# A change to a kernel

A Trainium2 kernel in Tile for eight cores. Each change is traced through the code before it is run; then its result is given, and at the end why.

## The inputs

From the reference program:

~~~python
kernel_name = 'mk_adj_preln_d2_adj_r2_c40eba'
_drawn_inputs = setup_float32
def setup_float32(seed: int=0):
    np.random.seed(seed)
    _w = jnp.asarray
    def _rec_inputs():
        import jax
        import jax.numpy as jnp
        _gk = jax.random.key(0)
        x = -0.0002037 + 1 * jax.random.normal(jax.random.fold_in(_gk, 1), (5000, 128), jnp.float32)
        _a = jax.random.bernoulli(jax.random.fold_in(_gk, 2), 0.0032, (5000, 5000))
        _af = _a.astype(jnp.float32)
        adj = _af
        return (x, adj)
    x, adj = _rec_inputs()
    def _L0_gnn_setup():
        import jax, jax.numpy as jnp
        import numpy as np
        N = 5000
        F = 128
        C = 16
        AL = 0.1
        EPS = 1e-12
        key = jax.random.key(0)
        k1, k2, k3, k4 = jax.random.split(key, 4)
        A = (jax.random.uniform(k1, (N, N)) > 0.99).astype(jnp.float32)
        x = jax.random.normal(k2, (N, F), dtype=jnp.float32)
        h0 = jax.random.normal(k3, (N, F), dtype=jnp.float32)
        labels = jax.random.randint(k4, (N,), 0, C)
        y = jax.nn.one_hot(labels, C, dtype=jnp.float32)
        return {'input': x, 'A': A, 'h0': h0, 'y': y}
    _L0_gnn_all = _L0_gnn_setup()
    _L0_gnn_in = {k: v for k, v in _L0_gnn_all.items() if k in ('h0', 'y')}
    del _L0_gnn_all
    def _L1_gnn_setup():
        import jax, jax.numpy as jnp
        import numpy as np
        N = 4096
        D = 128
        ALPHA = 0.2
        NEG_INF = -9000000000000000.0
        key = jax.random.key(0)
        k1, k2, k3, k4, k5, k6 = jax.random.split(key, 6)
        inputs = jax.random.normal(k1, (N, D), dtype=jnp.float32)
        adj = (jax.random.uniform(k2, (N, N)) < 32.0 / N).astype(jnp.float32)
        adj = jnp.maximum(adj, jnp.eye(N, dtype=jnp.float32))
        cmt_weight = jax.random.uniform(k3, (N, 1), dtype=jnp.float32)
        W = jax.random.normal(k4, (D, D), dtype=jnp.float32) * (1.0 / np.sqrt(D))
        a1 = jax.random.normal(k5, (D, 1), dtype=jnp.float32) * 0.1
        a2 = jax.random.normal(k6, (D, 1), dtype=jnp.float32) * 0.1
        return {'inputs': inputs, 'adj': adj, 'cmt_weight': cmt_weight, 'W': W, 'a1': a1, 'a2': a2}
    _L1_gnn_all = _L1_gnn_setup()
    _L1_gnn_in = {k: v for k, v in _L1_gnn_all.items() if k in ('cmt_weight', 'W', 'a1', 'a2')}
    del _L1_gnn_all
    return {'x': x, 'adj': adj, 'L0_gnn_h0': _L0_gnn_in['h0'], 'L0_gnn_y': _L0_gnn_in['y'], 'L1_gnn_cmt_weight': _L1_gnn_in['cmt_weight'], 'L1_gnn_W': _L1_gnn_in['W'], 'L1_gnn_a1': _L1_gnn_in['a1'], 'L1_gnn_a2': _L1_gnn_in['a2']}
def setup_float32(seed=0):
    import zlib
    import numpy as np
    out = dict(_drawn_inputs(seed))
    spreads = {}
    factors = {'L1_gnn_a1': 3.676}
    for name, (base, spread) in spreads.items():
        noise = np.random.default_rng([zlib.crc32(name.encode()), seed]).standard_normal(out[name].shape)
        drawn = base * np.exp(spread * noise) if base else spread * noise
        out[name] = jnp.asarray(drawn.astype(out[name].dtype))
    for name, factor in factors.items():
        out[name] = (out[name] * factor).astype(out[name].dtype)
    return out
def setup_inputs():
    return {k: jnp.asarray(v).astype(jnp.bfloat16) for k, v in setup_float32(0).items()}
~~~

## The kernel

This version passes the check below.

~~~python
import math
from contextlib import ExitStack
import concourse.bass as bass
from concourse import mybir
from concourse.masks import make_identity
AF = mybir.ActivationFunctionType
ALU = mybir.AluOpType
AX = mybir.AxisListType
BF = mybir.dt.bfloat16
F32 = mybir.dt.float32
U16 = mybir.dt.uint16
ET = mybir.EngineType
N, D, C = 5000, 128, 16
NT, NB, P = 40, 5, 128
NR = 8
TAIL = N - P
DUP = NT * P - N
PW = 136
HW_ = PW // 2
F0 = 40.0
RMAX = math.exp(0.8 * F0)
EPS = 1e-5
TINY = 1e-30
RW = 64
E1 = 3
def input_shard_spec():
    return {}
def kernel(tc, ins, outs):
    nc = tc.nc
    V, S, G, T = nc.vector, nc.scalar, nc.gpsimd, nc.tensor
    x, adj, h0, y = ins["x"], ins["adj"], ins["L0_gnn_h0"], ins["L0_gnn_y"]
    W, a1, a2 = ins["L1_gnn_W"], ins["L1_gnn_a1"], ins["L1_gnn_a2"]
    out = outs[0]
    pid = nc.partition_id()
    base4 = nc.s_assert_within(pid * 640 + 4 * P - (pid // 7) * DUP, 0, TAIL,
                               skip_runtime_bounds_check_because="4480 + 512 - 120 is the largest value, at pid 7")
    def row0(b):
        return pid * 640 + b * P if b < 4 else base4
    with (
        tc.sbuf_pool(name="cst", bufs=1) as cst,
        tc.sbuf_pool(name="big", bufs=1) as big,
        tc.sbuf_pool(name="sml", bufs=2) as sml,
        tc.tile_pool(name="drm", bufs=1, space=bass.MemoryType.DRAM) as drm,
        tc.psum_pool(name="pst", bufs=1) as pst,
        ExitStack() as late,
        ExitStack() as early,
    ):
        xs = big.tile([P, NB, D], BF, name="xs")
        hown = cst.tile([P, NB, D], BF, name="hown")
        at = big.tile([P, NB, NT, P], BF, name="at")
        ph1 = early.enter_context(tc.sbuf_pool(name="ph1", bufs=1))
        h = ph1.tile([P, NT, D], BF, name="h")
        attn = cst.tile([P, NB, P], BF, name="attn")
        yt = cst.tile([P, NT, 32], BF, name="yt")
        wn = cst.tile([P, D], BF, name="wn")
        av = cst.tile([P, 2], BF, name="av")
        h0s = cst.tile([P, NB, D], BF, name="h0s")
        V.memset(yt[:], 0.0)
        nc.sync.dma_start(out=xs[:, 0:4, :], in_=x[bass.ds(row0(0), 4 * P), :].rearrange("(b p) f -> p b f", p=P))
        nc.sync.dma_start(out=xs[:, 4, :], in_=x[bass.ds(row0(4), P), :])
        nc.scalar.dma_start(out=yt[:, 0:NT - 1, 0:C], in_=y[0:(NT - 1) * P, :].rearrange("(t p) c -> p t c", p=P))
        nc.scalar.dma_start(out=yt[:, NT - 1, 0:C], in_=y[TAIL:N, :])
        G.dma_start(out=wn[:], in_=W[:, :])
        G.dma_start(out=av[:, 0:1], in_=a2[:, :])
        G.dma_start(out=av[:, 1:2], in_=a1[:, :])
        S.preload_act_table_set("natural_log_exp_and_others")
        def load_at(b, lo, hi):
            nc.sync.dma_start_transpose(out=at[:, b, lo:hi, :], in_=adj[bass.ds(row0(b), P), lo * P:hi * P])
        load_at(0, 0, NT - 1)
        nc.sync.dma_start(out=attn[:, 0:4, :], in_=adj[bass.ds(row0(0), 4 * P), TAIL:N].rearrange("(b p) f -> p b f", p=P))
        nc.sync.dma_start(out=attn[:, 4, :], in_=adj[bass.ds(row0(4), P), TAIL:N])
        nc.sync.dma_start(out=h0s[:, 0:4, :], in_=h0[bass.ds(row0(0), 4 * P), :].rearrange("(b p) f -> p b f", p=P))
        nc.sync.dma_start(out=h0s[:, 4, :], in_=h0[bass.ds(row0(4), P), :])
        ident = cst.tile([P, P], BF, name="ident")
        tn = cst.tile([P, P], BF, name="tn")
        V.memset(tn[:], TINY * N / P)
        onesb = cst.tile([P, P], BF, name="onesb")
        V.memset(onesb[:], 1.0)
        epst = cst.tile([P, 1], F32, name="epst")
        V.memset(epst[:], EPS)
        negone = cst.tile([P, 1], F32, name="negone")
        V.memset(negone[:], -1.0)
        val = cst.tile([P, NT], BF, name="val")
        V.memset(val[:], 1.0)
        V.memset(val[0:DUP, NT - 1:NT], 0.0)
        vlast = cst.tile([P, RW], BF, name="vlast")
        V.memset(vlast[:], 1.0)
        V.memset(vlast[0:DUP, :], 0.0)
        vown = cst.tile([P, NB], F32, name="vown")
        V.tensor_copy(out=vown[:], in_=val[:, bass.ds(pid * NB, NB)])
        y4 = cst.tile([P, 10, P], BF, name="y4")
        own4 = cst.tile([P, NB, P], BF, name="own4")
        wcat = cst.tile([P, D + 2], BF, name="wcat")
        xh = cst.tile([P, NB, D], F32, name="xh")
        x1 = cst.tile([P, NB, D], F32, name="x1")
        x1p = cst.tile([P, NB, D], F32, name="x1p")
        x1d = drm.tile([NB * P, D], F32, name="x1d")
        payf = [cst.tile([P, n, HW_], F32, name=f"payf{k}") for k, n in enumerate((E1, NB - E1))]
        every = [big.tile([P, NR, n, HW_], F32, name=f"every{k}") for k, n in enumerate((E1, NB - E1))]
        for t in payf:
            V.memset(t[:], 0.0)
        rrow = cst.tile([P, NB, P], BF, name="rrow")
        fin = [cst.tile([P, n, D], BF, name=f"fin{k}") for k, n in enumerate((3, 2))]
        free = at[:].rearrange("p b t i -> p (b t i)")
        gath = [free[:, 0:3072].rearrange("p (r b f) -> p r b f", r=NR, f=D),
                free[:, 3072:5120].rearrange("p (r b f) -> p r b f", r=NR, f=D)]
        gv = free[:, 5120:11520].rearrange("p (k n) -> p k n", n=NB * P)
        xwv = free[:, 11520:19200].rearrange("p (k n) -> p k n", n=NB * P)
        rlv = free[:, 19200:25600].rearrange("p (k n) -> p k n", n=NB * P)
        mk = big.tile([P, NT, NB, P], BF, name="mk")
        with tc.psum_pool(name="psA", bufs=1) as psA, tc.psum_pool(name="psS", bufs=1) as psS:
            def y_prep():
                for q0, q1 in ((0, 8), (8, 10)):
                    tp = psA.tile([P, 8, P], BF, name="acc", bufs=2)
                    for q in range(q0, q1):
                        T.transpose(tp[:, q - q0, :], yt[:, 4 * q:4 * q + 4, :].rearrange("p a c -> p (a c)"), ident[:])
                    S.activation(out=y4[:, q0:q1, :], in_=tp[:, 0:q1 - q0, :], func=AF.Copy)
                yown = cst.tile([P, NB, 4, 32], BF, name="yown")
                V.tensor_copy(out=yown[:], in_=yt[:, bass.ds(pid * NB, NB), None, :].to_broadcast([P, NB, 4, 32]))
                tp = psA.tile([P, 8, P], BF, name="acc", bufs=2)
                for b in range(NB):
                    T.transpose(tp[:, b, :], yown[:, b, :, :].rearrange("p a c -> p (a c)"), ident[:])
                S.activation(out=own4[:], in_=tp[:, 0:NB, :], func=AF.Copy)
            def w_prep():
                tp = psA.tile([P, 8, P], BF, name="acc", bufs=2)
                T.transpose(tp[:, 0, :], wn[:], ident[:])
                wt = cst.tile([P, P], BF, name="wt")
                V.tensor_copy(out=wt[:], in_=tp[:, 0, :])
                tpf = psA.tile([P, 2], F32, name="acc", bufs=2)
                T.matmul(tpf[:], lhsT=wt[:], rhs=av[:], start=True, stop=True)
                V.tensor_copy(out=wcat[:, 0:D], in_=wn[:])
                V.tensor_copy(out=wcat[:, D:D + 2], in_=tpf[:])
            def tail_prep():
                tp = psA.tile([P, 8, P], BF, name="acc", bufs=2)
                for b in range(NB):
                    T.transpose(tp[:, b, :], attn[:, b, :], ident[:])
                V.tensor_copy(out=at[:, :, NT - 1, :], in_=tp[:, 0:NB, :])
            def warm(n):
                wm = psA.tile([P, D], F32, name="acc", bufs=2)
                for _ in range(n):
                    T.matmul(wm[:], lhsT=ident[:], rhs=onesb[:], start=True, stop=True)
            def ln_own():
                st = sml.tile([P, NB, 6], F32, name="st")
                for t in range(NB):
                    V.bn_stats(out=st[:, t, :], in_=xs[:, t, :])
                mv = sml.tile([P, 4, NB], F32, name="mv")
                s, d, m2, _ = (mv[:, k, :] for k in range(4))
                V.tensor_tensor(out=d, in0=st[:, :, 1], in1=st[:, :, 4], op=ALU.subtract)
                V.tensor_tensor(out=m2, in0=st[:, :, 2], in1=st[:, :, 5], op=ALU.add)
                V.tensor_tensor(out=s, in0=st[:, :, 1], in1=st[:, :, 4], op=ALU.add)
                V.tensor_tensor(out=d, in0=d, in1=d, op=ALU.mult)
                V.scalar_tensor_tensor(out=m2, in0=d, scalar=32.0, in1=m2, op0=ALU.mult, op1=ALU.add)
                rs = sml.tile([P, NB], F32, name="rs")
                S.activation(out=rs[:], in_=m2, func=AF.Ln, scale=1.0 / D, bias=epst[:])
                S.activation(out=rs[:], in_=rs[:], func=AF.Exp, scale=-0.5)
                V.tensor_tensor(out=rs[:], in0=rs[:], in1=vown[:], op=ALU.mult)
                nmr = sml.tile([P, NB], F32, name="nmr")
                V.scalar_tensor_tensor(out=nmr[:], in0=s, scalar=-0.5, in1=rs[:], op0=ALU.mult, op1=ALU.mult)
                for t in range(NB):
                    if t < 3:
                        V.tensor_scalar(out=hown[:, t, :], in0=xs[:, t, :], scalar1=rs[:, t:t + 1],
                                        scalar2=nmr[:, t:t + 1], op0=ALU.mult, op1=ALU.add)
                    else:
                        S.activation(out=hown[:, t, :], in_=xs[:, t, :], func=AF.Relu,
                                     scale=rs[:, t:t + 1], bias=nmr[:, t:t + 1])
                V.tensor_scalar(out=hown[:, 0:3, :], in0=hown[:, 0:3, :], scalar1=0.0, scalar2=None, op0=ALU.max)
            LAG = 4
            THIRDS = ((0, 3, 6), (3, 6, 18), (6, 10, 32))
            tiles = {}
            ct = pst.tile([P, 3, 136], F32, name="ct")
            rsums = psA.tile([P, 8, RW], F32, name="rsums")
            def scores(b, t, mid=lambda: None):
                q0, q1, _ = THIRDS[t]
                ss = ph1.tile([P, 16, P], BF, name="ss", bufs=LAG + 2)
                ab = ph1.tile([P, 16, P], BF, name="ab", bufs=LAG)
                tiles[b, t] = ss, ab
                sp = [psS.tile([P, 4, P], F32, name=f"sp{g}") for g in range(4)]
                def half(gs):
                    for q in range(q0, q1):
                        for g in gs:
                            T.matmul(sp[g][:, q - q0, :], lhsT=y4[32 * g:32 * g + 32, q, :],
                                     rhs=own4[32 * g:32 * g + 32, b, :], start=True, stop=True,
                                     tile_position=(32 * g, 0))
                    for g in gs:
                        S.activation(out=ss[:, g:4 * (q1 - q0):4, :], in_=sp[g][:, 0:q1 - q0, :], func=AF.Copy)
                half((0, 1))
                mid()
                half((2, 3))
            def share(b, t):
                q0, q1, p0 = THIRDS[t]
                return q0, q1, p0 + 4 * (b == NB - 1 and t == 2)
            def mult(b, t):
                q0, q1, p0 = share(b, t)
                ss, ab = tiles[b, t]
                n, k = 4 * (q1 - q0), p0 - 4 * q0
                G.tensor_tensor(out=ss[:, k:n, :], in0=ss[:, k:n, :], in1=at[:, b, p0:4 * q1, :], op=ALU.mult)
                V.tensor_tensor(out=ss[:, 0:k, :], in0=ss[:, 0:k, :], in1=at[:, b, 4 * q0:p0, :], op=ALU.mult)
            def absol(b, t):
                q0, q1, _ = THIRDS[t]
                ss, ab = tiles[b, t]
                n = 4 * (q1 - q0)
                V.tensor_scalar(out=ab[:, 0:n, :].bitcast(U16), in0=ss[:, 0:n, :].bitcast(U16),
                                scalar1=0x7FFF, scalar2=None, op0=ALU.bitwise_and)
            def prod(b, t):
                q0, q1, _ = THIRDS[t]
                ss, ab = tiles[b, t]
                if t == 0:
                    tiles[b] = psA.tile([P, D], F32, name="acc", bufs=2), rsums[:, b, :]
                for j in range(4 * q0, 4 * q1):
                    T.matmul(tiles[b][0][:], lhsT=ss[:, j - 4 * q0, :], rhs=h[:, j, :], start=(j == 0), stop=(j == NT - 1))
            def rowsum(b, t):
                q0, q1, _ = THIRDS[t]
                ss, ab = tiles[b, t]
                for j in range(4 * q0, 4 * q1):
                    T.matmul(tiles[b][1], lhsT=ab[:, j - 4 * q0, :], rhs=vlast[:] if j == NT - 1 else onesb[:, 0:RW], start=(j == 0), stop=(j == NT - 1))
            def chain(b):
                acc, rsum = tiles[b]
                ri = sml.tile([P, 1], F32, name="ri")
                st = sml.tile([P, 6], F32, name="st2")
                mv = sml.tile([P, 2], F32, name="mv2")
                rs = sml.tile([P, 1], F32, name="rs2")
                rs8 = sml.tile([P, 2], F32, name="rs8")
                rsv = sml.tile([P, 1], F32, name="rsv")
                rsb = sml.tile([P, 1], BF, name="rsb")
                z = sml.tile([P, D], BF, name="z")
                zt = sml.tile([P, P], BF, name="zt")
                r = sml.tile([P, 1], F32, name="r")
                dd = sml.tile([P, 1], F32, name="dd")
                dg = sml.tile([P, P], BF, name="dg")
                pk, bb = (0, b) if b < E1 else (1, b - E1)
                pay = payf[pk][:].bitcast(BF)
                pf = payf[pk][:, bb, D // 2 + 1:D // 2 + 4]
                held = {}
                def bank():
                    if not held:
                        cb = ct[:, b, :] if b < 3 else psS.tile([P, 512], F32, name=f"sp{b - 3}")
                        held.update(cb=cb, wp=cb[:, 0:D + 2])
                    return held["cb"], held["wp"]
                def s0():
                    V.tensor_scalar(out=ri[:], in0=rsum[:, 0:1], scalar1=1e-12, scalar2=1.0 / 0.9, op0=ALU.max, op1=ALU.mult)
                def s1():
                    V.reciprocal(out=ri[:], in_=ri[:])
                def s2():
                    V.scalar_tensor_tensor(out=x1[:, b, :], in0=acc[:], scalar=ri[:], in1=xh[:, b, :],
                                           op0=ALU.mult, op1=ALU.add)
                    nc.sync.dma_start(out=x1d[b * P:(b + 1) * P, :], in_=x1[:, b, :])
                def s3():
                    V.bn_stats(out=st[:], in_=x1[:, b, :])
                def s4():
                    V.bn_aggr(out=mv[:], in_=st[:])
                def s4a():
                    S.activation(out=rs[:], in_=mv[:, 1:2], func=AF.Ln, bias=epst[:])
                    S.activation(out=rs[:], in_=rs[:], func=AF.Exp, scale=-0.5)
                def s5():
                    V.tensor_scalar(out=z[:], in0=x1[:, b, :], scalar1=mv[:, 0:1], scalar2=0.0, op0=ALU.subtract, op1=ALU.max)
                def s5a():
                    G.tensor_scalar(out=rs8[:, 0:1], in0=rs[:], scalar1=0.8, scalar2=None, op0=ALU.mult)
                    G.tensor_scalar(out=rs8[:, 1:2], in0=rs[:], scalar1=0.2, scalar2=None, op0=ALU.mult)
                    G.tensor_tensor(out=rsv[:], in0=rs[:], in1=vown[:, b:b + 1], op=ALU.mult)
                    G.tensor_tensor(out=rsb[:], in0=rs[:], in1=vown[:, b:b + 1], op=ALU.mult)
                def s6():
                    cb, wp = bank()
                    T.transpose(cb[:, 0:P // 2].bitcast(BF), z[:], ident[:])
                def s6a():
                    cb, wp = bank()
                    V.tensor_copy(out=zt[:], in_=cb[:, 0:P // 2].bitcast(BF))
                def s7():
                    cb, wp = bank()
                    T.matmul(wp, lhsT=zt[:], rhs=wcat[:], start=True, stop=True)
                    T.matmul(cb[:, D + 2:D + 3], lhsT=z[:], rhs=rsb[:], start=True, stop=True)
                def s7b():
                    cb, wp = bank()
                    S.activation(out=dd[:], in_=wp[:, D:D + 1], func=AF.Exp, scale=rs8[:, 1:2])
                    S.activation(out=r[:], in_=wp[:, D + 1:D + 2], func=AF.Exp, scale=rs8[:, 0:1])
                    S.activation(out=pf[:, 1:2], in_=wp[:, D:D + 1], func=AF.Exp, scale=rs8[:, 0:1])
                    S.activation(out=pf[:, 0:1], in_=wp[:, D:D + 1], func=AF.Copy, scale=rs[:])
                    S.activation(out=pf[:, 2:3], in_=cb[:, D + 2:D + 3], func=AF.Copy)
                    if b < NB - 1:
                        S.activation(out=pay[:, bb, D:D + 1], in_=dd[:], func=AF.Copy)
                def s7a():
                    cb, wp = bank()
                    V.tensor_scalar(out=pay[:, bb, 0:D], in0=wp[:, 0:D], scalar1=rsv[:], scalar2=dd[:], op0=ALU.mult, op1=ALU.mult)
                    if b == NB - 1:
                        V.tensor_scalar(out=pay[:, bb, D:D + 1], in0=dd[:], scalar1=vown[:, b:b + 1], scalar2=None, op0=ALU.mult)
                def s8():
                    V.tensor_scalar(out=r[:], in0=r[:], scalar1=RMAX, scalar2=None, op0=ALU.min)
                    V.tensor_scalar(out=dg[:], in0=ident[:], scalar1=r[:], scalar2=None, op0=ALU.mult)
                def s9():
                    cb, wp = bank()
                    T.matmul(cb[:, 0:P], lhsT=onesb[:], rhs=dg[:], start=True, stop=True)
                def s9a():
                    cb, wp = bank()
                    S.activation(out=rrow[:, b, :], in_=cb[:, 0:P], func=AF.Copy)
                return {(1, "v"): s0, (1, "a"): s1, (1, "b"): s2, (1, "c"): s3, (2, "v"): s4, (2, "a"): s5,
                        (3, "m"): s4a, (3, "q"): s6, (3, "c"): s5a, (4, "v"): s6a, (5, "m"): s7, (5, "e"): s7b,
                        (6, "v"): s7a, (6, "a"): s8, (7, "q"): s9, (8, "m"): s9a}
            live = []
            def slot(i, name):
                for i0, c in live:
                    if (i - i0, name) in c:
                        c[i - i0, name]()
            def mask(b, t):
                lo, hi = 4 * THIRDS[t][0], 4 * THIRDS[t][1]
                V.tensor_scalar(out=mk[:, lo:hi, b, :], in0=at[:, b, lo:hi, :], scalar1=0.0, scalar2=None, op0=ALU.is_gt)
            def gprep(b, eng):
                eng.tensor_tensor(out=gv[:, 0:NR, b * P:(b + 1) * P], in0=mk[:, 4::NB, b, :],
                                  in1=rrow[:, b, None, :].to_broadcast([P, NR, P]), op=ALU.mult)
                eng.tensor_tensor(out=gv[:, NR:NR + 2, b * P:(b + 1) * P], in0=mk[:, 3 * NB + 2::4 * NB, b, :],
                                  in1=rrow[:, b, None, :].to_broadcast([P, 2, P]), op=ALU.mult)
            with tc.manual_schedule(engines={ET.PE, ET.Activation, ET.DVE, ET.Pool}):
                make_identity(nc, ident[:])
                ln_own()
                y_prep()
                w_prep()
                with tc.collective(replica_groups=[list(range(8))], shared_outs=[h[:]], sems=1) as ch:
                    ch.remote_dma_broadcast_einops(h[:].rearrange("p (r b) f -> p r b f", r=NR), hown[:],
                                                   remote_sem=ch.sems[0], repeat="R p b f -> S p R b f")
                    ch.wait_inc(ch.sems[0], 16, acquire=[h[:]])
                for b in range(1, NB):
                    cuts = (0, NT - 1) if b < NB - 1 else (0, 24, NT - 1)
                    for lo, hi in zip(cuts, cuts[1:]):
                        load_at(b, lo, hi)
                order = [(b, t) for b in range(NB) for t in range(3)]
                def send(k):
                    cc.remote_dma_broadcast_einops(every[k][:], payf[k][:], remote_sem=cc.sems[k], repeat="R p b f -> S p R b f")
                last = len(order)
                LATE_MASKS = {14: (3, 0), 15: (3, 1), 16: (3, 2), 20: (4, 0), 21: (4, 1), 22: (4, 2)}
                made = 0
                for i in range(last + LAG + 9):
                    lag = LAG if i < 8 else 3 if i < 11 else 2
                    done = []
                    while made < min(i - lag + 1, last):
                        done.append(order[made])
                        made += 1
                    def mid():
                        slot(i, "m")
                        for d in done:
                            prod(*d)
                    if i < last:
                        scores(*order[i], mid=mid)
                    else:
                        mid()
                    for d in done:
                        rowsum(*d)
                    if i == 2:
                        tail_prep()
                    if i == 3:
                        V.scalar_tensor_tensor(out=xh[:], in0=h0s[:], scalar=0.1, in1=xs[:], op0=ALU.mult, op1=ALU.add)
                    slot(i, "p")
                    slot(i, "v")
                    slot(i, "e")
                    if i < last:
                        mult(*order[i])
                    slot(i, "a")
                    if 1 <= i < last + 1:
                        absol(*order[i - 1])
                    slot(i, "b")
                    if 1 <= i < last + 1 and order[i - 1][0] < 3:
                        mask(*order[i - 1])
                    slot(i, "c")
                    live += [(i, chain(b)) for b, t in done if t == 2]
                    slot(i, "q")
                    if i == last:
                        cc = late.enter_context(tc.collective(
                            replica_groups=[list(range(8))], shared_outs=[t[:] for t in every] + gath, sems=4))
                    if i == 17:
                        send(0)
                    if i == 16:
                        gprep(0, G)
                    if i == 17:
                        gprep(1, G)
                    if i == 20:
                        gprep(2, G)
                    if i == 22:
                        send(1)
                    if i in LATE_MASKS:
                        mask(*LATE_MASKS[i])
                    if i == 23:
                        gprep(3, V)
                gprep(4, V)
            nc.sync.dma_start(out=x1p[:], in_=x1d[:].rearrange("(p b) f -> p b f", b=NB))
        with tc.psum_pool(name="ps2", bufs=1, reuse_waits="tile") as ps2:
            for k in range(2):
                cc.wait_inc(cc.sems[k], 16, acquire=[every[k][:]])
            accs = ps2.tile([P, NB, 512], F32, name="accs")
            started = set()
            def gather_rows(w, r, k, t):
                for b in range(NB):
                    T.matmul(accs[:, b, 0:D + 1], lhsT=w[:, b::NB], rhs=every[k][:].bitcast(BF)[:, r, t, 0:D + 1],
                             start=(b not in started), stop=False)
                    started.add(b)
            rr = rrow[:].rearrange("p b i -> p (b i)")
            nx = nr = 0
            for k, n in enumerate((E1, NB - E1)):
                for r in range(NR):
                    for t in range(n):
                        jt = r * NB + k * E1 + t
                        mj = mk[:, jt, :, :].rearrange("p b i -> p (b i)")
                        e = every[k][:, r, t, D // 2 + 2:D // 2 + 3]
                        if k * E1 + t == 4 or (k * E1 + t == 2 and r in (3, 7)):
                            g = gv[:, r if k else NR + r // 4, :]
                            w = rlv[:, nr, :]
                            nr += 1
                            S.activation(out=w, in_=g, func=AF.Relu, scale=e, bias=negone[:])
                            gather_rows(mj, r, k, t)
                        else:
                            w = xwv[:, nx % 12, :]
                            nx += 1
                            V.tensor_scalar(out=w, in0=rr, scalar1=e, scalar2=1.0, op0=ALU.mult, op1=ALU.max)
                            eng = G if k * E1 + t == 1 or (k and r in (1, 4, 6)) else V
                            eng.tensor_tensor(out=w, in0=w, in1=mj, op=ALU.mult)
                        gather_rows(w, r, k, t)
            ut = cst.tile([P, 2], F32, name="ut")
            for k in range(2):
                V.tensor_reduce(out=ut[:, k:k + 1], in_=every[k][:, :, :, D // 2 + 3], axis=AX.XY, op=ALU.add)
            V.tensor_tensor(out=ut[:, 0:1], in0=ut[:, 0:1], in1=ut[:, 1:2], op=ALU.add)
            utb = cst.tile([P, P], BF, name="utb")
            V.tensor_scalar(out=utb[:], in0=onesb[:], scalar1=ut[:, 0:1], scalar2=TINY, op0=ALU.mult, op1=ALU.mult)
            for b in range(NB):
                T.matmul(accs[:, b, 0:D], lhsT=utb[:], rhs=wn[:], start=False, stop=False)
                T.matmul(accs[:, b, D:D + 1], lhsT=tn[:], rhs=onesb[:, 0:1], start=False, stop=True)
            rd = cst.tile([P, NB], F32, name="rd")
            for k, (b0, b1) in enumerate(((0, 3), (3, 5))):
                V.reciprocal(out=rd[:, b0:b1], in_=accs[:, b0:b1, D])
                nu = sml.tile([P, 3, D], F32, name="nu")
                for b in range(b0, b1):
                    S.activation(out=nu[:, b - b0, :], in_=accs[:, b, 0:D], func=AF.Relu, scale=rd[:, b:b + 1])
                V.tensor_tensor(out=fin[k][:], in0=nu[:, 0:b1 - b0, :], in1=x1p[:, b0:b1, :], op=ALU.add)
                cc.remote_dma_broadcast_einops(gath[k], fin[k][:], remote_sem=cc.sems[2 + k], repeat="R p b f -> S p R b f")
            for k, (b0, b1) in enumerate(((0, 3), (3, 5))):
                cc.wait_inc(cc.sems[2 + k], 16, acquire=[gath[k]])
                nb = b1 - b0
                eng = (nc.sync, nc.scalar)[k]
                eng.dma_start(out=out[0:7 * 640, :].rearrange("(r p b) f -> p r b f", r=7, b=NB)[:, :, b0:b1, :],
                              in_=gath[k][:, 0:7, :, :])
                eng.dma_start(out=out[4480:4990, :].rearrange("(p b) f -> p b f", b=NB)[:, b0:b1, :],
                              in_=gath[k][0:102, 7, :, :])
                if k == 0:
                    eng.dma_start(out=out[4990:4992, :][None], in_=gath[k][102:103, 7, 0:2, :])
                    eng.dma_start(out=out[4992:4993, :][None], in_=gath[k][126:127, 7, 2:3, :])
                else:
                    eng.dma_start(out=out[4993:4995, :][None], in_=gath[k][126:127, 7, 0:2, :])
                eng.dma_start(out=out[4995:5000, :][None][:, b0:b1, :], in_=gath[k][127:128, 7, :, :])
~~~

## The check

Each version is built for the chip and then run in the instruction-level simulator with its race detector on. The run must end, and the outputs must be finite and agree with the reference within bounds. A version can fail by a data race, a semaphore race, a deadlock, NaN or inf, wrong values, a read of memory that it has not written, or a refusal by the build. The simulator fills memory that was never written with NaN and refuses most reads of bytes that still belong to an earlier tile. Tile gives a tile its slot at its first write; tiles of one tag take their slots in the order in which the code first writes them, while other ready work may be reordered; a deadlock over slots is found when the kernel is built. The race detector takes semaphore waits and drains, with what follows from them, as order. Queue order serves between TensorE's matmuls and transposes, except in the row-tile case below; on another engine it does not order a compute instruction's write after an earlier compute instruction's read, whatever the distance. It also counts as data races, when nothing orders them, two engines on one PSUM bank and 32-partition quadrant, reads included; two matmuls from different row tiles of one tiling mode into one bank and quadrant; and two Pool instructions in which different Q7 cores both read or both write the same 16 partitions, the cores being counted from each operand's start partition. A wait on an engine's compute instruction covers its earlier compute instructions. Most reads of SBUF or PSUM bytes last written under another tensor's name are refused, padding included.

## Change 1, to the kernel above

~~~diff
--- before.py
+++ after.py
@@ -78,6 +78,9 @@
         V.memset(onesb[:], 1.0)
         epst = cst.tile([P, 1], F32, name="epst")
         V.memset(epst[:], EPS)
+        lnc = cst.tile([P, 2], F32, name="lnc")
+        V.memset(lnc[:, 0:1], math.log(0.8))
+        V.memset(lnc[:, 1:2], math.log(0.2))
         negone = cst.tile([P, 1], F32, name="negone")
         V.memset(negone[:], -1.0)
         val = cst.tile([P, NT], BF, name="val")
@@ -220,7 +223,7 @@
                 mv = sml.tile([P, 2], F32, name="mv2")
                 rs = sml.tile([P, 1], F32, name="rs2")
                 rs8 = sml.tile([P, 2], F32, name="rs8")
-                rsv = sml.tile([P, 1], F32, name="rsv")
+                ln = sml.tile([P, 1], F32, name="ln")
                 rsb = sml.tile([P, 1], BF, name="rsb")
                 z = sml.tile([P, D], BF, name="z")
                 zt = sml.tile([P, P], BF, name="zt")
@@ -249,15 +252,18 @@
                 def s4():
                     V.bn_aggr(out=mv[:], in_=st[:])
                 def s4a():
-                    S.activation(out=rs[:], in_=mv[:, 1:2], func=AF.Ln, bias=epst[:])
-                    S.activation(out=rs[:], in_=rs[:], func=AF.Exp, scale=-0.5)
+                    S.activation(out=ln[:], in_=mv[:, 1:2], func=AF.Ln, bias=epst[:])
+                    S.activation(out=rs[:], in_=ln[:], func=AF.Exp, scale=-0.5)
+                    S.activation(out=rs8[:, 0:1], in_=ln[:], func=AF.Exp, scale=-0.5, bias=lnc[:, 0:1])
+                    S.activation(out=rs8[:, 1:2], in_=ln[:], func=AF.Exp, scale=-0.5, bias=lnc[:, 1:2])
+                    if b < NB - 1:
+                        S.activation(out=rsb[:], in_=ln[:], func=AF.Exp, scale=-0.5)
                 def s5():
                     V.tensor_scalar(out=z[:], in0=x1[:, b, :], scalar1=mv[:, 0:1], scalar2=0.0, op0=ALU.subtract, op1=ALU.max)
                 def s5a():
-                    G.tensor_scalar(out=rs8[:, 0:1], in0=rs[:], scalar1=0.8, scalar2=None, op0=ALU.mult)
-                    G.tensor_scalar(out=rs8[:, 1:2], in0=rs[:], scalar1=0.2, scalar2=None, op0=ALU.mult)
-                    G.tensor_tensor(out=rsv[:], in0=rs[:], in1=vown[:, b:b + 1], op=ALU.mult)
-                    G.tensor_tensor(out=rsb[:], in0=rs[:], in1=vown[:, b:b + 1], op=ALU.mult)
+                    if b == NB - 1:
+                        V.tensor_tensor(out=rsb[:], in0=rs[:], in1=vown[:, b:b + 1], op=ALU.mult)
+                        V.tensor_tensor(out=rs[:], in0=rs[:], in1=vown[:, b:b + 1], op=ALU.mult)
                 def s6():
                     cb, wp = bank()
                     T.transpose(cb[:, 0:P // 2].bitcast(BF), z[:], ident[:])
@@ -279,7 +285,7 @@
                         S.activation(out=pay[:, bb, D:D + 1], in_=dd[:], func=AF.Copy)
                 def s7a():
                     cb, wp = bank()
-                    V.tensor_scalar(out=pay[:, bb, 0:D], in0=wp[:, 0:D], scalar1=rsv[:], scalar2=dd[:], op0=ALU.mult, op1=ALU.mult)
+                    V.tensor_scalar(out=pay[:, bb, 0:D], in0=wp[:, 0:D], scalar1=rs[:], scalar2=dd[:], op0=ALU.mult, op1=ALU.mult)
                     if b == NB - 1:
                         V.tensor_scalar(out=pay[:, bb, D:D + 1], in0=dd[:], scalar1=vown[:, b:b + 1], scalar2=None, op0=ALU.mult)
                 def s8():
@@ -327,7 +333,7 @@
                 LATE_MASKS = {14: (3, 0), 15: (3, 1), 16: (3, 2), 20: (4, 0), 21: (4, 1), 22: (4, 2)}
                 made = 0
                 for i in range(last + LAG + 9):
-                    lag = LAG if i < 8 else 3 if i < 11 else 2
+                    lag = LAG if i < 8 else 3 if i < 11 else 2 if i < last else 1
                     done = []
                     while made < min(i - lag + 1, last):
                         done.append(order[made])
@@ -338,10 +344,14 @@
                             prod(*d)
                     if i < last:
                         scores(*order[i], mid=mid)
+                        for d in done:
+                            rowsum(*d)
                     else:
-                        mid()
-                    for d in done:
-                        rowsum(*d)
+                        for d in done:
+                            prod(*d)
+                        for d in done:
+                            rowsum(*d)
+                        slot(i, "m")
                     if i == 2:
                         tail_prep()
                     if i == 3:
@@ -349,11 +359,11 @@
                     slot(i, "p")
                     slot(i, "v")
                     slot(i, "e")
+                    if 1 <= i < last + 1:
+                        absol(*order[i - 1])
+                    slot(i, "a")
                     if i < last:
                         mult(*order[i])
-                    slot(i, "a")
-                    if 1 <= i < last + 1:
-                        absol(*order[i - 1])
                     slot(i, "b")
                     if 1 <= i < last + 1 and order[i - 1][0] < 3:
                         mask(*order[i - 1])
~~~

### Trace

Step 1. Hunks in diff order.
- New constant tile `lnc` [128, 2] F32, holding ln 0.8 and ln 0.2 (8 bytes per partition).
- In `chain`, tile `rsv` goes and tile `ln` comes: same shape, same pool `sml`, new tag.
- `s4a` writes Ln into `ln`, then four Exps into `rs`, both columns of `rs8`, and for b < 4 `rsb`.
- `s5a` loses four Pool operations. For b = 4 only, two Vector multiplies write `rsb` and mask `rs` in place.
- `s7a` takes `rs` as scalar1.
- `lag` becomes 1 from i = `last`.
- From i = `last`, the loop issues prods, then rowsums, then slot "m".
- `absol` and slot "a" move ahead of `mult`.

Step 2. `lnc`: three lines matter. `V.memset(lnc[:, 0:1], math.log(0.8))` and its twin write both columns before the loop. `s4a` reads them as [P,1] F32 biases, which is the pointer form the Trainium skill gives for an ACTIVATE in "ScalarE: Activation LUTs". Each column read was written under that name. Growth is 8 bytes for `lnc`, padded to 32; `ln` replaces `rsv` at equal size. The space is settled.

Step 3. `s4a` values: ln = Ln(var + eps), so Exp(-0.5·ln + ln 0.8) = 0.8·rs, and the second column is 0.2·rs. These equal the removed Pool products. `rsb` for b < 4 is rs in BF16 without `vown`. Is the mask needed there? `val` is zero only at `val[0:DUP, NT - 1:NT]`, tile 39, which is pid 7's tile b = 4. So `vown` is 1 for b < 4, and the values agree. Exp and Ln sit in the preloaded set `natural_log_exp_and_others`.

Step 4. `rs` masked in place for b = 4: who reads `rs` afterwards? `s7b` has `S.activation(out=pf[:, 0:1], in_=wp[:, D:D + 1], func=AF.Copy, scale=rs[:])`, then `s7a` uses `scalar1=rs[:]`. `s7a` wanted the masked value. `pf[:, 0:1]` is column D//2+1 = 65 of `every`. The second phase reads column 66 (`D // 2 + 2`) and column 67 (`D // 2 + 3`), plus the BF columns 0 to 128, which end in F32 column 64. Column 65 is never consumed, so the change of value there is harmless. `rs8` comes from `ln`, not from the masked `rs`. The two multiplies are ordered by Tile's tracked dependencies: the first reads `rs`, the second overwrites it, and both are on Vector.

Step 5. `absol` before `mult`: at trip i, `absol(*order[i - 1])` reads `ss` of i-1, whose Pool and Vector halves were issued at trip i-1. `mult(*order[i])` writes `ss` of i, a different tile of the six-slot tag. At i = 1, `absol(order[0])` follows `mult(order[0])` from trip 0. Slot "a" holds `s1`, `s5`, `s8`; these need `s0`, `s4` and `s7b`, issued earlier in slots "v" and "e" or in earlier trips. No cycle comes of it.

Step 6. The lag line: `2 if i < last else 1`, with `last = len(order)` = 15. The count of `made`, by `while made < min(i - lag + 1, last)`:
- i = 7: lag 4, limit 4, made 4.
- i = 8: lag 3, limit 6, made 6.
- i = 10: limit 8. i = 11: lag 2, limit 10.
- i = 13: limit 12, done = order[11] = (3, 2).
- i = 14: limit 13, done = order[12] = (4, 0), made 13.
- i = 15: lag 1, limit min(15, 15) = 15, done = order[13], order[14] = (4, 1), (4, 2).

Step 7. What does trip 15 issue for (4, 2)? Its `prod` reads `ss`, whose scores copy and `mult` were issued at trip 14, so that input exists. Next comes, in the else branch, `for d in done: rowsum(*d)`. `rowsum(4, 2)` runs j from 24 to 39 with `lhsT=ab[:, j - 4 * q0, :]`, 16 blocks of that tile's `ab`.

Step 8. Who writes the `ab` of (4, 2)? The only writer is `absol`, with `V.tensor_scalar(out=ab[:, 0:n, :].bitcast(U16), ...)`. `scores` only makes the tile with `ab = ph1.tile(...)`. `absol(*order[14])` is called when i - 1 = 14, that is at i = 15, under `if 1 <= i < last + 1`. In the loop body that line stands after the rowsums, after slots "m", "p", "v" and "e". So at trip 15 the sixteen rowsum matmuls are traced before the sole write of their stationary operand.

Step 9. Could another order rescue it? In the earlier lag of 2, the last item came at i = 16, one trip after its `absol`. With lag 1 the distance is zero, and the rowsum stands first. The moved `absol` only passed `mult` and slot "a"; it did not pass the rowsum. For order[13] the write came at i = 14, so that rowsum is sound. Dependencies are taken from the code as traced, so the (4, 2) rowsum has no write before it to wait on; the later `absol` becomes a write after a read.

Step 10. What are the bytes? The `ab` tag has four slots and a tile gets its slot at its first write. This tile has none when read, and the bytes it would occupy last held an earlier tile, (3, 1) by the count of four (order[10]). Either reading is of a tile never written. Stale finite values in `rsums[:, 4, :]` would only appear if that read were let through, which the check refuses.

Step 11. Remaining places, briefly. The b = 4 chain now enters `live` at trip 15, so `s7a` falls at 21 and `send(1)` at 22 follows it. `s9a` falls at 23, inside the 28 trips, ahead of `gprep(4, V)`. For b = 3, live at 13, `s9a` falls at 21, before `gprep(3, V)` at 23. For b = 2, live at 11, `s7a` in slot "v" of 17 precedes `send(0)`. The spare banks `sp0`, `sp1` are first used at trips 16 and 18, after the last scores at 14. Nothing further is wrong there.

Step 12. Weighing. The arithmetic of the moved scale factors holds. The fault of steps 7 to 10 is fixed by the trace order and does not depend on a schedule: `rowsum(4, 2)` reads `ab` before `absol(4, 2)` first writes it. The forecast is a refusal as a read of a tile not yet written. A lesser possibility is that the builder reports the same fault itself, as a refusal or as a slot that never comes; the printed lines do not show which message would appear.

Verdict before the run: it reads memory that it has not written, or goes out of bounds (chance of passing: 4 in 100).

### Result

The version read memory that it had not written, or went out of bounds.

~~~text
concourse.bass_interp.WorkerFailure: Worker process crashed during simulation: 1 (exit code 1), 2 (exit code 1), 3 (exit code 1), 4 (exit code 1), 5 (exit code 1), 6 (exit code 1), 7 (exit code 1), 8 (exit code 1)
Worker 1 raised RuntimeError: Attempt to read data for sbuf tensor ab_1067 (id: 121) accessed memory that's potentially conflicting with
- ab_765 (line 178, id: 89)
(The other workers' errors are in this exception's `raised`, and on stderr.)
~~~

## Trying a fix

Steps 7 to 10 found this fault. `ab_1067` is likely the tile of (4, 2), read by `rowsum` at trip 15, and `ab_765` the earlier tile, likely (3, 1), whose bytes it meets. A repair must trace `absol(4, 2)` before that `rowsum`, exactly once, keeping lag 1.

~~~diff
--- before.py
+++ after.py
@@ -350,4 +350,6 @@
                         for d in done:
                             prod(*d)
+                        if i == last:
+                            absol(*order[i - 1])
                         for d in done:
                             rowsum(*d)
@@ -360,5 +362,5 @@
                     slot(i, "v")
                     slot(i, "e")
-                    if 1 <= i < last + 1:
+                    if 1 <= i < last:
                         absol(*order[i - 1])
                     slot(i, "a")
~~~

At trip 15 `absol(4, 2)` now precedes both rowsums, and the later call ends at trip 14, so each item gets one. Its `ab` slot was last read by `rowsum(3, 1)` at trip 12. The chain of b = 4 starts four trips after that of b = 2; with two buffers per tag, its `rs` at 18 follows the last read at 17, and `z` at 17 follows `s7` at 16. A fault hidden by the refusal remains the smaller risk. Chance of passing: 90 in 100.

The patched version passed the check.

The pass confirms that `rowsum(4, 2)` no longer reads its `ab` before the write; the patched version was not run on a chip. It does not tell which item owned `ab_765`. The patch cures the fault and keeps lag 1 and every other edit of the change. It gives up only the old place of that one `absol`: at trip 15 it now stands ahead of slots "v" and "e". Neither hunk was run alone.

## Why change 1 failed

The check's rules decide it: a tile takes its slot at its first write, and most reads of bytes that still belong to an earlier tile are refused, this matmul's among them. Tile draws its waits from the code as traced, so a write traced later gives the read nothing to wait for. Before the change, lag 2 kept these lines safe: (4, 2) was consumed at trip 16, one trip after its `absol`.

A chip would be harmed too (not run): the read stands before the write, so leftover bytes would enter `rsums` for tile b = 4 and spoil the row sum it divides by.

The trace in hindsight. Steps 6 and 8 decided it, and both hold: the count supplied the trip, and the sole writer of the tile's `ab` stood after its `rowsum` in it. Step 10's guess that the bytes last held (3, 1) rests on the four slots of the tag; the message confirms an earlier `ab` tile but does not say which pair. Step 12 left open whether the builder would report the fault; the result settles that the build went through and the simulator refused the read. Steps 2, 3, 4, 5 and 11 cleared other edits, and the patched version passes with those edits in place.

To carry over. When a software-pipelined loop's lag is shortened, recount the trip in which each item is consumed. A producer call in an earlier trip stands before its consumer already; one in the same trip must stand above it in the loop body.
